# A change to a kernel

A Trainium2 kernel in raw Bass for eight cores. Each change is traced through the code before it is run; then its result is given, and at the end why.

## The inputs

From the reference program:

~~~python
kernel_name = 'mk_seq_preln_d1_jaxref_1024_9df861'
~~~

The reference program's inputs, by name, type and shape, before any split over the cores:

~~~text
L0_attn_x: float32 [4, 4096, 1024]
L0_attn_W_qkv: float32 [3072, 1024]
L0_attn_conv_w: float32 [3072, 1, 4]
L0_attn_W_z: float32 [1024, 1024]
L0_attn_W_b: float32 [16, 1024]
L0_attn_W_a: float32 [16, 1024]
L0_attn_dt_bias: float32 [16]
L0_attn_A_log: float32 [16]
L0_attn_W_out: float32 [1024, 1024]
L0_ffn_G1_R: float32 [1, 32, 4, 32]
L0_ffn_G2_R: float32 [4, 16, 1, 16]
L0_ffn_G1_I: float32 [1, 32, 4, 32]
L0_ffn_G2_I: float32 [4, 16, 1, 16]
L0_ffn_bias_real: float32 [512]
L0_ffn_bias_imag: float32 [512]
~~~

## The kernel

This version passes the check below. Parts that the changes do not touch are left out, as marked.

~~~python
import numpy as np
import contextlib
import concourse.bass as bass
import concourse.mybir as mybir
F32 = mybir.dt.float32
BF16 = mybir.dt.bfloat16
AF = mybir.ActivationFunctionType
ALU = mybir.AluOpType
H, HD, D, CDIM = 16, 64, 1024, 3072
TT = 512
SPLIT = 5
NCH = 4
MASKNEG = -57344.0
NW, ND, NP, NK = 5, 6, 7, 4
def host_prep(inputs):
    f = lambda k: np.asarray(inputs[k], np.float32)
    x = f("L0_attn_x")
    W_qkv, conv_w, W_z = f("L0_attn_W_qkv"), f("L0_attn_conv_w"), f("L0_attn_W_z")
    W_b, W_a, W_out = f("L0_attn_W_b"), f("L0_attn_W_a"), f("L0_attn_W_out")
    dtb, alog = f("L0_attn_dt_bias"), f("L0_attn_A_log")
    br, bi = f("L0_ffn_bias_real"), f("L0_ffn_bias_imag")
    wall = np.concatenate([W_qkv, W_z], 0)
# ... lines 23 to 48 left out
    bones = np.zeros((128, 8, 32), np.float32)
    bones32 = np.zeros((128, 8, 32), np.float32)
    for cc in range(8):
        for par in range(2):
            bones[par * 64:(par + 1) * 64, cc, 16 * (cc % 2) + par] = 1.0
            bones32[par * 64:(par + 1) * 64, cc, 16 + 2 * cc + par] = 1.0
    blk = np.tile(np.repeat(np.eye(64, dtype=np.float32), 2, axis=1), (1, 4))
    mrow = np.tile(np.where(np.arange(128)[None, :] < 2 * np.arange(64)[:, None],
                            np.float32(MASKNEG), np.float32(0.0)), (1, 16))
    ind16 = -np.repeat(np.eye(16, dtype=np.float32), 128, axis=1)
    def t1(G1):
        g = np.transpose(G1[0], (2, 1, 0)).reshape(4, 8, 4, 32)
        return np.repeat(g, 16, axis=1).transpose(1, 0, 2, 3).reshape(128, 512)
    def t2(G2):
        g = np.transpose(G2[:, :, 0, :], (2, 0, 1)).reshape(16, 64)
        return np.tile(g, (8, 1))
    common = dict(
        wcat=wcat, woutd=wout, wab=wab, cw=cw, prow=prow,
        sel=sel, mask32=mask32,
        bones=bones.reshape(128, 256), bonesq=(bones * 0.004096).reshape(128, 256),
        bones32=bones32.reshape(128, 256),
        i128=np.eye(128, dtype=np.float32),
        ind48=np.tile(ind16, (3, 1)),
# ... lines 72 to 79 left out
    for core in range(8):
# ... lines 81 to 86 left out
class Lane:
    def __init__(self, eng, name, sem):
        self.e = eng
        self.name = name
        self.h = sem
        self.v = 0
        self.seen = {}
    def mark(self, ins):
        ins.then_inc(self.h, 1)
        self.v += 1
        return (self, self.v)
    def need(self, *toks):
        for tok in toks:
            if tok is None:
                continue
            src, val = tok
            if val <= 0 or self.seen.get(src.name, 0) >= val:
                continue
            self.e.wait_ge(src.h, val)
            self.seen[src.name] = val
class Slot:
    def __init__(self, name, sem, begun):
        self.name = name
        self.h = sem
        self.v = 16 * begun
    def go(self, lane, out, in_):
        lane.e.dma_start(out=out, in_=in_).then_inc(self.h, 16)
        self.v += 16
        return (self, self.v)
    def gotr(self, lane, out, in_):
        lane.e.dma_start_transpose(out=out, in_=in_).then_inc(self.h, 16)
        self.v += 16
        return (self, self.v)
    @property
    def tok(self):
        return (self, self.v)
def build_program():
    nc = bass.Bass("TRN2", target_bir_lowering=False)
    es = contextlib.ExitStack()
    def din(name, shape):
        return nc.dram_tensor(name, list(shape), F32, kind="ExternalInput").ap()
    def dint(name, shape, dt):
        return nc.dram_tensor(name, list(shape), dt, kind="Internal").ap()
    d_x = din("x", [8 * TT, D])
    d_half = nc.dram_tensor("half", [1, 1], mybir.dt.int32, kind="ExternalInput").ap()
# ... lines 132 to 148 left out
    y = nc.dram_tensor("y", [SPLIT * TT, D], F32, kind="ExternalOutput").ap()
# ... lines 150 to 154 left out
    sb = lambda name, shape, dt=BF16: es.enter_context(nc.sbuf_tensor(name, shape, dt))[:]
    wout = sb("s_wout", [128, 8, 1024])
    wbig = sb("s_wbig", [128, 8, 1024])
    wr = [sb(f"s_w{i}", [128, 1024]) for i in range(NW)]
    dr = [sb(f"s_d{i}", [128, 512]) for i in range(ND)]
    lnxT = [sb(f"s_lnxT{i}", [128, 8, TT]) for i in range(2)]
# ... lines 161 to 166 left out
    qsq = sb("s_qsq", [128, 8, 128])
    eb = sb("s_eb", [128, 8, TT])
    xa = [sb(f"s_xa{i}", [128, D], F32) for i in range(2)]
    x2 = [sb(f"s_x2{i}", [128, D], F32) for i in range(3)]
    lnx = [sb(f"s_lnx{i}", [128, D]) for i in range(2)]
    ln2 = sb("s_ln2", [128, D])
    ln2T = [sb(f"s_ln2T{i}", [128, 8, 128]) for i in range(2)]
    vtok = sb("s_vtok", [128, 1024])
    ktil = sb("s_ktil", [128, 1024])
    dsb = sb("s_dsb", [128, 2048])
    o2 = dsb[:, 0:1024]
    og = sb("s_og", [128, 1024])
    gated = sb("s_gated", [128, 1024])
    rb = sb("s_rb", [128, 8, 128], F32)
    S_f = sb("s_S", [128, 512], F32)
# ... lines 182 to 184 left out
    ga = sb("s_ga", [128, 128], F32)
# ... lines 186 to 194 left out
    ssb = sb("s_ssb", [128, 128], F32)
# ... lines 196 to 202 left out
    mask32 = sb("s_mask32", [128, 32], F32)
    bones = sb("s_bones", [128, 8, 32])
    bonesq = sb("s_bonesq", [128, 8, 32])
    bones32 = sb("s_bones32", [128, 8, 32])
    i128f = sb("s_i128f", [128, 128], F32)
    i128b = sb("s_i128b", [128, 128])
    biasb = sb("s_biasb", [128, 1024])
    cst = sb("s_cst", [128, 4], F32)
    ft1 = [x2[0][:, 0:512], x2[0][:, 512:1024]]
    ft2 = [x2[1][:, 0:64], x2[1][:, 64:128]]
    facc = x2[1][:, 512:1024]
    ftmp = x2[2][:, 0:512]
    pR = [es.enter_context(nc.psum_tensor(f"pR{i}", [128, 512], F32))[:] for i in range(3)]
    pG = es.enter_context(nc.psum_tensor("pG", [128, 512], F32))[:]
    pA = es.enter_context(nc.psum_tensor("pA", [128, 1024], F32))[:]
    pB = es.enter_context(nc.psum_tensor("pB", [128, 1024], F32))[:]
    pAb = pA.bitcast(BF16)
    sems = {}
    def sem(name):
        if name not in sems:
            sems[name] = es.enter_context(nc.semaphore(name))
        return sems[name]
    def slots(name, n):
        return [Slot(f"{name}{i}", sem(f"{name}{i}"), f"{name}{i}" in begun) for i in range(n)]
    begun = set()
    def begin(eng, name, out, in_):
        eng.dma_start(out=out, in_=in_).then_inc(sem(name), 16)
        begun.add(name)
    def boot():
        for m in range(4):
            begin(nc.sync, f"qxa{m}", x2[m - 2] if m in (2, 3) else xa[m],
                  d_x[m * 128:(m + 1) * 128, :])
        begin(nc.gpsimd, "qwc0", wr[0], d_w[8])
        begin(nc.gpsimd, "qc0", wab.rearrange("p a b -> p (a b)"), d_wab)
        begin(nc.gpsimd, "qc5", i128b, d_i128)
        begin(nc.sync, "qc1", i128f, d_i128)
        begin(nc.sync, "qc2", cw.rearrange("p a b -> p (a b)"), d_cw)
        begin(nc.sync, "qc3", prow[:, 0:6], d_prow)
        begin(nc.gpsimd, "qc4", bones32.rearrange("p a b -> p (a b)"), d_bones32)
    def emit(NPRE, NOWN):
        NT = NPRE + NOWN
        P = Lane(nc.tensor, "mP", sem("mP"))
        V = Lane(nc.vector, "mV", sem("mV"))
        S = Lane(nc.scalar, "mS", sem("mS"))
        G = Lane(nc.gpsimd, "mG", sem("mG"))
        Y = Lane(nc.sync, "mY", sem("mY"))
# ... lines 249 to 259 left out
        q_rb = slots("qrb", 2)
        c_i = [6]
        def cload(lane, out, in_):
            c_i[0] += 1
            return q_c[c_i[0] - 1].go(lane, out, in_)
        def xrow(m):
            return d_x[m * 128:(m + 1) * 128, :]
        def xbuf(m):
            return x2[m - 2] if m in (2, 3) else xa[m % 2]
        xa_tok, norm_tok = {}, {}
        def x_load(m):
            if m >= 4 * NT or m in xa_tok:
                return
            Y.need(norm_tok.get(m - 4 if m in (4, 5) else m - 2))
            xa_tok[m] = q_xa[m if m in (2, 3) else m % 2].go(Y, xbuf(m), xrow(m))
# ... lines 275 to 283 left out
        for val, col in ((1e-5, 0), (1.0, 1), (1e-6, 2), (6.4e-11, 3)):
# ... lines 285 to 291 left out
        def cc_order(u):
            if u < NPRE:
                return list(range(8, 24))
            return list(range(8, 24)) + list(range(0, 8)) + list(range(24, 32))
# ... lines 296 to 312 left out
        def w_keep(i):
            u, cc = w_uses[i]
            if wscr_tok.get(cc) is None:
                Y.need(w_tok[i])
                wscr_tok[cc] = q_ws[i % NW].go(Y, wscr[cc], wr[i % NW])
# ... lines 318 to 333 left out
        def d_keep(i):
            u, cc = d_uses[i]
            if dscr_tok.get(cc) is None:
                Y.need(d_tok[i])
                dscr_tok[cc] = q_ds[i % ND].go(Y, dscr[cc], dr[i % ND])
        st_tok, tr_tok = {}, {}
        stream_done = {}
        def ln1_stats(m):
            if m >= 4 * NT:
                return
            bn = bnA[m % 2]
            V.need(xa_tok[m], norm_tok.get(m - 2))
            V.e.bn_stats(out=bn[:, 0:6], in_=xbuf(m)[:, 0:512])
            t = V.mark(V.e.bn_stats(out=bn[:, 6:12], in_=xbuf(m)[:, 512:1024]))
            V.need(t)
            st_tok[m] = V.mark(V.e.bn_aggr(out=bn[:, 12:14], in_=bn[:, 0:12]))
        def rstd(bn, tok):
            S.need(tok)
            t = S.mark(S.e.activation(out=bn[:, 14:15], in_=bn[:, 13:14], func=AF.Ln, bias=EPS5))
            S.need(t)
            return S.mark(S.e.activation(out=bn[:, 15:16], in_=bn[:, 14:15], func=AF.Exp,
                                         scale=-0.5))
        rs_tok = {}
        def ln1_rstd(m):
            if m < 4 * NT:
                rs_tok[m] = rstd(bnA[m % 2], st_tok[m])
# ... lines 360 to 385 left out
        ring_free = [None, None, None]
        ring_i = [0]
        def ring():
            i = ring_i[0] % 3
            ring_i[0] += 1
            P.need(ring_free[i])
            return i, pR[i]
# ... lines 393 to 395 left out
        def spos(u, cc):
            return (cc - 8) % 24
        def own_halo(u, cc):
            return u == NPRE > 0 and cc < 8
        def halo_in(u, E):
            k = len([cc for cc in E if not own_halo(u, cc)])
            V.need(*[conv_tok[x] for x in pre_user if x is not None])
            if k:
                p0 = spos(u, E[0])
                V.need(halo_saved[0])
                halo_tok[u] = V.mark(V.e.tensor_copy(out=pre[:, 0:k, 0:3],
                                                     in_=halo[:, p0:p0 + k, 0:3]))
        def halo_out(u, E):
            p0, k = spos(u, E[0]), len(E)
            V.need(*[evac_tok[(u, cc)] for cc in E[-2:]], halo_tok[u])
            halo_saved[0] = V.mark(V.e.tensor_copy(out=halo[:, p0:p0 + k, 0:3],
                                                   in_=pre[:, 0:k, 512:515]))
        silu_tok, ksq_tok, k2_tok, z_tok = {}, {}, {}, {}
        att_done = {}
        og_tok = {}
# ... lines 416 to 419 left out
        def proj_mm(u, cc):
            i = w_pos[(u, cc)]
            P.need(w_tok[i], *[tr_tok[4 * u + c] for c in range(4)])
            k, ps = ring()
            w = wr[i % NW]
            for dc in range(8):
                ins = P.e.matmul(ps, w[:, dc * 128:(dc + 1) * 128], lnxT[u % 2][:, dc, :],
                                 start=(dc == 0), stop=(dc == 7))
            t = P.mark(ins)
            return i, k, ps, t
# ... lines 430 to 453 left out
        def k2_flush(left):
            while len(pend_k2) > left:
                u, cc, kb = pend_k2.pop(0)
                P.need(ksq_tok[(u, cc)], gate_read[0], t_bones32)
                for c in range(4):
                    ins = P.e.matmul(pG[32 * c:32 * c + 32, 128:256], bones32[:, cc - 8, :],
                                     ksq[kb][:, c * 128:(c + 1) * 128],
                                     start=(cc == 8), stop=(cc == 15), tile_position=(0, 32 * c))
                k2_tok[(u, cc)] = ksq_user[kb] = P.mark(ins)
# ... lines 463 to 484 left out
        def zproj(u, cc):
            i, k, ps, t = proj_mm(u, cc)
            proj_tok[(u, cc)] = t
            w_keep(i)
            w_issue(i + NW)
            S.need(t, og_tok.get(4 * (u - 1 - NPRE) + 3))
            z_tok[(u, cc)] = ring_free[k] = S.mark(S.e.activation(
                out=zT[:, cc - 24, :], in_=ps, func=AF.Silu))
        gtok = {}
        A_tok = {}
        gate_free = [None]
        sA = {}
        def gates_a(u):
            P.need(*[tr_tok[4 * u + c] for c in range(4)])
            P.need(t_wab, gate_free[0])
            for dc in range(8):
                for c in range(4):
                    ins = P.e.matmul(pG[32 * c:32 * c + 32, 0:128], wab[:, dc, :],
                                     lnxT[u % 2][:, dc, c * 128:(c + 1) * 128],
                                     start=(dc == 0), stop=(dc == 7), tile_position=(0, 32 * c))
            gtok["ab"] = P.mark(ins)
# ... lines 506 to 533 left out
        def gates_b3(u):
            if u < NPRE:
                return
            G.need(sA["st"], D_tok.get(4 * (u - 2 - NPRE) + 3))
            for s3 in range(3):
                q_b3[s3].go(G, b3[u % 2][16 * s3:16 * s3 + 16, :].rearrange(
                    "h (c t) -> h c t", c=4),
                    ascr[u - NPRE][:, 0:16, s3, :].rearrange("c h t -> h c t"))
        def gates_c(u):
            S.need(k2_tok[(u, 15)])
            t = S.mark(S.e.activation(out=ga, in_=pG[:, 128:256], func=AF.Ln, bias=EPS6))
            V.need(t, A_tok[u])
            t = V.mark(V.e.scalar_tensor_tensor(out=gA, in0=ga, scalar=prow[:, 5:6], op0=ALU.mult,
                                                in1=gA, op1=ALU.add))
            gtok["At"] = t
            V.need(t)
            gtok["bias"] = V.mark(V.e.tensor_tensor(out=gcol[:, 0:1], in0=gA[:, 127:128],
                                                    in1=prow[:, 4:5], op=ALU.mult))
# ... lines 552 to 570 left out
        def gates_e(u):
            P.need(gtok["ek"], gtok["rhs"], t_i128f, t_sel)
            P.e.transpose(out=pG[:, 256:384], in_=gEK, identity=i128f)
            t = gtok["tr"] = P.mark(P.e.matmul(pG[:, 384:416], sel, rhs32, start=True, stop=True))
            V.need(t)
            V.need(*ek_done.get(u - 2, ()))
            V.e.tensor_copy(out=ekT[u % 2], in_=pG[:, 256:384])
            gate_free[0] = gtok["ekT"] = V.mark(V.e.tensor_copy(out=gam[u % 2],
                                                               in_=pG[:, 384:416]))
            ek_tok[u] = gate_free[0]
        ek_tok, ek_done = {}, {}
        eb_tok = {}
        def eb_load(u):
            if u < NPRE:
                return
            G.need(*[q.tok for q in q_e])
            G.need(oT_tok.get(4 * (u - 1 - NPRE) + 3))
            toks = []
            for par in range(2):
                src = escr[u - NPRE].rearrange("h c t -> h (c t)")[par:16:2, :]
                toks.append(q_eb[par].go(G, eb[par * 64:(par + 1) * 64, :, :],
                                         src[None, :, :].broadcast_to([64, 8, TT])))
            eb_tok[u] = toks
        psA_free = [[]]
        psB_free = [[]]
        D_tok, oT_tok = {}, {}
        i51_tok = {}
        tv, tk, P0_tok, P1_tok = {}, {}, {}, {}
        exp_tok = {}
        U_tok, S_tok, Sb_tok, Sg_tok = {}, {}, {}, {}
        ss_tok, ssb_tok, r_tok, o2_tok = {}, {}, {}, {}
        gat_tok, out_tok, x2_tok, x2ld_tok, y_tok, yst_tok = {}, {}, {}, {}, {}, {}
        qt_tok, qsq_tok = {}, {}
        norm2_tok, l2_tok, l2st_tok, l2rs_tok, ffn_tok = {}, {}, {}, {}, {}
        def i51_load(n):
            if n >= 4 * NOWN:
                return
            u, c = NPRE + n // 4, n % 4
            G.need(sA["st"], D_tok.get(n - 1), None)
            i51_tok[n] = q_i.go(G, ind51[48:51, :].rearrange("s (h t) -> s h t", h=16),
                                ascr[u - NPRE][c, 0:16, :, :].rearrange("h s t -> s h t"))
        def tvk(g):
            t, c = g // 4, g % 4
            P.need(*psA_free[0])
            P.need(t_i128b, silu_tok[(t, 23)], silu_tok[(t, 15)])
            po = post[t % 2]
            for j in range(8):
                ins = P.e.transpose(out=pAb[:, j * 128:(j + 1) * 128],
                                    in_=po[:, 16 + j, c * 128:(c + 1) * 128], identity=i128b)
            t1_ = P.mark(ins)
            for j in range(8):
                ins = P.e.transpose(out=pAb[:, 1024 + j * 128:1024 + (j + 1) * 128],
                                    in_=po[:, 8 + j, c * 128:(c + 1) * 128], identity=i128b)
            t2_ = P.mark(ins)
            e = ekT[t % 2]
            V.need(t1_, ek_tok[t], U_tok.get(g - 1))
            tv[g] = V.mark(V.e.tensor_tensor(
                out=vtok.rearrange("p (h w) -> p h w", w=64),
                in0=pAb[:, 0:1024].rearrange("p (h w) -> p h w", w=64),
                in1=e[:, 32 * c + 16:32 * c + 32, None].broadcast_to([128, 16, 64]), op=ALU.mult))
            V.need(t2_)
            tk[g] = V.mark(V.e.tensor_tensor(
                out=ktil.rearrange("p (h w) -> p h w", w=64),
                in0=pAb[:, 1024:2048].rearrange("p (h w) -> p h w", w=64),
                in1=e[:, 32 * c:32 * c + 16, None].broadcast_to([128, 16, 64]), op=ALU.mult))
            psA_free[0] = [tk[g]]
            if c == 3:
                ek_done[t] = (tk[g],)
        def decay(n, h2):
            t, c = NPRE + n // 4, n % 4
            ps, fr = (pB, psB_free) if h2 == 0 else (pA, psA_free)
            P.need(*fr[0])
            P.need(i51_tok[n], *[q.tok for q in q_b3])
            P.need(late["ind"], late["mrow"], late["b30"], late["b31"])
            ih = ind51[:, h2 * 1024:(h2 + 1) * 1024].rearrange(
                "k (ql two c) -> k two ql c", ql=4, two=2, c=128)
            for par in range(2):
                pq = ps[:, par * 512:(par + 1) * 512]
                ins = P.e.matmul(pq, b3[t % 2][:, c * 128:(c + 1) * 128], ih[:, par, :, :],
                                 start=True, stop=True)
            tok = P.mark(ins)
            D_tok[n] = tok
            S.need(tok, oT_tok.get(n - 1), ss_tok.get(n - 1))
            dd = dsb[:, h2 * 1024:(h2 + 1) * 1024]
            fr[0] = [S.mark(S.e.activation(out=dd, in_=ps, func=AF.Exp))]
            G.need(fr[0][0])
            d3 = dd.rearrange("p (a b) -> p a b", a=8)
            exp_tok[(n, h2)] = G.mark(G.e.affine_select(
                out=d3, in_=d3, pattern=[[0, 8], [1, 128]], compare_op=ALU.is_ge, fill=zero_reg,
                base=0, channel_multiplier=-1))
        def qk(n, h2):
            t, c = NPRE + n // 4, n % 4
            ps, fr = (pB, psB_free) if h2 == 0 else (pA, psA_free)
            P.need(*fr[0])
            po = post[t % 2]
            sl = slice(c * 128, (c + 1) * 128)
            P.need(silu_tok[(t, 7)])
            for ql in range(4):
                cc = h2 * 4 + ql
                for par in range(2):
                    rows = slice(par * 64, par * 64 + 64)
                    ins = P.e.matmul(ps[:, par * 512 + ql * 128:par * 512 + (ql + 1) * 128],
                                     po[rows, 8 + cc, sl], po[rows, cc, sl],
                                     start=True, stop=True, tile_position=(par * 64, 0))
            tok = P.mark(ins)
            V.need(tok, exp_tok[(n, h2)])
            dd = dsb[:, h2 * 1024:(h2 + 1) * 1024]
            (P0_tok, P1_tok)[h2][n] = V.mark(V.e.tensor_tensor(out=dd, in0=ps, in1=dd, op=ALU.mult))
            fr[0] = [V_last()]
        def V_last():
            return (V, V.v)
        def qtil(n):
            t, c = NPRE + n // 4, n % 4
            sl = slice(c * 128, (c + 1) * 128)
            V.need(*eb_tok[t])
            V.need(silu_tok[(t, 7)])
            qt_tok[n] = V.mark(V.e.tensor_tensor(out=eb[:, :, sl], in0=post[t % 2][:, 0:8, sl],
                                                 in1=eb[:, :, sl], op=ALU.mult))
            G.need(silu_tok[(t, 7)], ss_tok.get(n - 1))
            qsq_tok[n] = G.mark(G.e.tensor_tensor(out=qsq, in0=post[t % 2][:, 0:8, sl],
                                                  in1=post[t % 2][:, 0:8, sl], op=ALU.mult))
        def oT(n):
            t, c = NPRE + n // 4, n % 4
            g = 4 * t + c
            sl = slice(c * 128, (c + 1) * 128)
            P.need(*psB_free[0])
            P.need(tv[g], P0_tok[n], qt_tok[n], Sb_tok.get(g - 1))
            halves = []
            for hb in range(2):
                if hb == 1:
                    P.need(P1_tok[n])
                for h in range(8 * hb, 8 * hb + 8):
                    cc, par = h // 2, h % 2
                    col = hb * 1024 + par * 512 + ((h % 8) // 2) * 128
                    P.e.matmul(pB[par * 64:par * 64 + 64, cc * 128:(cc + 1) * 128],
                               vtok[:, h * 64:(h + 1) * 64], dsb[:, col:col + 128],
                               start=(h % 8 < 2), stop=False, tile_position=(0, par * 64))
                for h in range(8 * hb, 8 * hb + 8):
                    cc, par = h // 2, h % 2
                    rows = slice(par * 64, par * 64 + 64)
                    ins = P.e.matmul(pB[rows, cc * 128:(cc + 1) * 128],
                                     S_b[rows, cc * 64:(cc + 1) * 64], eb[rows, cc, sl],
                                     start=False, stop=(h % 8 >= 6),
                                     tile_position=(par * 64, par * 64))
                halves.append(P.mark(ins))
            oT_tok[n] = halves[1]
            V.need(z_tok[(t, 31)], gat_tok.get(n - 1))
            for hb in range(2):
                hc = slice(hb * 512, hb * 512 + 512)
                S.need(halves[hb])
                o2_tok[n] = S.mark(S.e.activation(out=o2[:, hc], in_=pB[:, hc], func=AF.Square))
                V.need(o2_tok[n])
                og_tok[n] = V.mark(V.e.tensor_tensor(
                    out=og[:, hc].rearrange("p (a b) -> p a b", a=4),
                    in0=pB[:, hc].rearrange("p (a b) -> p a b", a=4),
                    in1=zT[:, 4 * hb:4 * hb + 4, sl], op=ALU.mult))
            psB_free[0] = [o2_tok[n], og_tok[n]]
            if c == 3:
                att_done[t] = (oT_tok[n], qt_tok[n], qsq_tok[n])
        def state_decay(g):
            t, c = g // 4, g % 4
            G.need(S_tok.get(g - 1), Sb_tok.get(g - 1), ek_tok[t])
            gsl = gam[t % 2][:, 8 * c:8 * c + 8]
            S3 = S_f.rearrange("p (a b) -> p a b", a=8)
            Sg_tok[g] = G.mark(G.e.tensor_tensor(
                out=S3, in0=S3, in1=gsl[:, :, None].broadcast_to([128, 8, 64]), op=ALU.mult))
        def state(g):
            t, c = g // 4, g % 4
            n = g - 4 * NPRE
            P.need(*psA_free[0])
            P.need(tv[g], tk[g])
            for h in range(16):
                cc, par = h // 2, h % 2
                ins = P.e.matmul(pA[par * 64:par * 64 + 64, cc * 64:(cc + 1) * 64],
                                 ktil[:, h * 64:(h + 1) * 64], vtok[:, h * 64:(h + 1) * 64],
                                 start=(h < 2), stop=(h >= 14), tile_position=(0, par * 64))
            U_tok[g] = P.mark(ins)
            if c == 3 and t < NPRE:
                att_done[t] = (U_tok[g],)
            if n >= 0:
                P.need(o2_tok[n], qsq_tok[n], t_bones, t_bonesq)
                for w_, o_ in ((bones, o2.rearrange("p (a b) -> p a b", a=8)), (bonesq, qsq)):
                    for cc in (0, 2, 4, 6, 1, 3, 5, 7):
                        q0 = 32 * (cc // 2)
                        ins = P.e.matmul(pA[q0:q0 + 32, 512:640], w_[:, cc, :], o_[:, cc, :],
                                         start=(w_ is bones and cc % 2 == 0),
                                         stop=(w_ is bonesq and cc % 2 == 1),
                                         tile_position=(0, q0))
                ss_tok[n] = P.mark(ins)
            V.need(U_tok[g], Sg_tok[g])
            S_tok[g] = V.mark(V.e.tensor_tensor(out=S_f, in0=S_f, in1=pA[:, 0:512], op=ALU.add))
            fr = [S_tok[g]]
            if n >= 0:
                V.need(ss_tok[n], r_tok.get(n - 1))
                ssb_tok[n] = V.mark(V.e.tensor_copy(out=ssb, in_=pA[:, 512:640]))
                fr.append(ssb_tok[n])
            psA_free[0] = fr
            if n >= -1:
                G.need(S_tok[g], oT_tok.get(n))
                Sb_tok[g] = G.mark(G.e.tensor_copy(out=S_b, in_=S_f))
            if c == 3:
                ek_done[t] = (*ek_done[t], Sg_tok[g])
        def r_act(n):
            S.need(ssb_tok[n], q_r[0].tok, q_r[1].tok)
            t = S.mark(S.e.activation(out=ssb, in_=ssb, func=AF.Ln, scale=1.0 / 64, bias=EPS11))
            S.need(t)
            r_tok[n] = S.mark(S.e.activation(out=r32, in_=ssb, func=AF.Exp, scale=-0.5))
            G.need(r_tok[n])
            for par in range(2):
                q_r[par].go(G, rscr[n, par], r32[par:128:16, :])
        def r_load(n):
            G.need(q_r[0].tok, q_r[1].tok, gat_tok.get(n - 1))
            for par in range(2):
                q_rb[par].go(G, rb[par * 64:(par + 1) * 64, :, :],
                             rscr[n, par][None, :, :].broadcast_to([64, 8, 128]))
        def gate_out(n):
            V.need(q_rb[0].tok, q_rb[1].tok, out_tok.get(n - 1))
            gat_tok[n] = V.mark(V.e.tensor_tensor(
                out=gated.rearrange("p (a b) -> p a b", a=8),
                in0=og.rearrange("p (a b) -> p a b", a=8), in1=rb, op=ALU.mult))
        def xr_load(n):
            if n >= 4 * NOWN:
                return
            Y.need(yst_tok.get(n - 3), ffnw[0])
            x2ld_tok[n] = q_x2[n % 3].go(Y, x2[n % 3], xrow(4 * NPRE + n))
        def outproj(n):
            P.need(*psB_free[0])
            P.need(gat_tok[n], late["wout"])
            for cc in range(8):
                for hf in range(2):
                    ins = P.e.matmul(pB[:, hf * 512:(hf + 1) * 512],
                                     gated[:, cc * 128:(cc + 1) * 128],
                                     wout[:, cc, hf * 512:(hf + 1) * 512],
                                     start=(cc == 0), stop=(cc == 7))
            out_tok[n] = P.mark(ins)
            V.need(out_tok[n], x2ld_tok[n])
            x2_tok[n] = V.mark(V.e.tensor_tensor(out=x2[n % 3], in0=pB, in1=x2[n % 3], op=ALU.add))
            psB_free[0] = [x2_tok[n]]
        def ln2_stats(n):
            bn = bnB[n % 2]
            V.need(x2_tok[n], norm2_tok.get(n - 2))
            V.e.bn_stats(out=bn[:, 0:6], in_=x2[n % 3][:, 0:512])
            t = V.mark(V.e.bn_stats(out=bn[:, 6:12], in_=x2[n % 3][:, 512:1024]))
            V.need(t)
            l2st_tok[n] = V.mark(V.e.bn_aggr(out=bn[:, 12:14], in_=bn[:, 0:12]))
        def ln2_rstd(n):
            l2rs_tok[n] = rstd(bnB[n % 2], l2st_tok[n])
        def ln2_norm(n):
            bn = bnB[n % 2]
            V.need(l2rs_tok[n], l2_tok.get(n - 1))
            t = norm2_tok[n] = V.mark(V.e.tensor_scalar(
                out=ln2, in0=x2[n % 3], scalar1=bn[:, 12:13], scalar2=bn[:, 15:16],
                op0=ALU.subtract, op1=ALU.mult))
            Y.need(t, ffn_tok.get(n - 2))
            l2_tok[n] = q_tr2[n % 2].gotr(Y, ln2T[n % 2], ln2)
        xb_tok = {}
        def add_bias(n):
            G.need(norm2_tok[n], late["bias"])
            xb_tok[n] = G.mark(G.e.tensor_tensor(out=x2[n % 3], in0=x2[n % 3], in1=biasb,
                                                 op=ALU.add))
        def ffn(n):
            P.need(*psA_free[0])
            P.need(l2_tok[n], ffnw[0])
            for dg in range(8):
                for hf in range(2):
                    ins = P.e.matmul(pA[:, hf * 512:(hf + 1) * 512], ln2T[n % 2][:, dg, :],
                                     wbig[:, dg, hf * 512:(hf + 1) * 512],
                                     start=(dg == 0), stop=(dg == 7))
            ffn_tok[n] = P.mark(ins)
            V.need(ffn_tok[n], xb_tok[n])
            y_tok[n] = V.mark(V.e.tensor_tensor(out=x2[n % 3], in0=pA, in1=x2[n % 3],
                                                op=ALU.add))
            psA_free[0] = [y_tok[n]]
        def y_store(n):
            Y.need(y_tok[n])
            yst_tok[n] = q_y[n % 3].go(Y, y[n * 128:(n + 1) * 128, :], x2[n % 3])
        def unfold():
            toks = [cload(Y, ft1[0], d_t1[0]), cload(Y, ft1[1], d_t1[1]),
                    cload(Y, ft2[0], d_t2[0]), cload(Y, ft2[1], d_t2[1])]
            V.need(*toks)
            t = None
            for k in range(2):
                for rc in range(4):
                    a = ft1[k][:, rc * 128:(rc + 1) * 128]
                    for c in range(4):
                        V.need(t)
                        t = V.mark(V.e.tensor_tensor(
                            out=(facc if c == 0 else ftmp).rearrange("p (b e) -> p b e", b=32),
                            in0=a[:, c * 32:(c + 1) * 32, None].broadcast_to([128, 32, 16]),
                            in1=ft2[k][:, None, c * 16:(c + 1) * 16].broadcast_to([128, 32, 16]),
# ... lines 861 to 880 left out
        def uf(k):
            for _ in range(k):
                if unfolding[0] is not None and next(unfolding[0], "over") == "over":
                    unfolding[0] = None
# ... lines 885 to 905 left out
        S.need(t_prow)
        t = S.mark(S.e.activation(out=prow[:, 7:8], in_=prow[:, 2:3], func=AF.Exp))
        V.need(t)
        t_coef = V.mark(V.e.tensor_scalar(out=prow[:, 6:7], in0=prow[:, 7:8], scalar1=-1.0,
                                          scalar2=None, op0=ALU.mult))
        E_own = [[8, 9, 10, 11, 12, 13, 14], [15, 16, 17, 18, 19, 20, 21],
                 [22, 23, 0, 1, 2, 3, 4], [5, 6, 7]]
        ZS = list(range(24, 32))
        def late_consts():
            late["ind"] = cload(G, ind51[0:48, :], d_ind48)
            late["mrow"] = cload(G, ind51[51:115, :], d_mrow)
            late["b30"] = cload(G, b3[0][48:115, :], d_ones3)
            late["b31"] = cload(G, b3[1][48:115, :], d_ones3)
            late["bias"] = cload(G, biasb, d_bias.broadcast_to([128, 1024]))
        RATE = 3 if NPRE == 0 else 1
        for t in range(-1, NT + 1):
            for s in range(NCH):
                u = t + 1
                g = 4 * t + s
                own = NPRE <= t < NT
                att = 0 <= t < NT
                n = g - 4 * NPRE
                m = 4 * (t + 2) + s
                if n - 2 >= 4 * NOWN:
                    continue
                streaming = u < NT
                if streaming:
                    E = E_own[s] if u >= NPRE else list(range(8 + 4 * s, 12 + 4 * s))
                    Z = ZS if (u >= NPRE and s == 3) else []
                else:
                    E, Z = [], []
                E0, E, C, Z = list(E), list(E), list(E), list(Z)
                def fe(k=1):
                    for _ in range(k):
                        if E:
                            j = len(E0) - len(E)
                            proj(u, E.pop(0), j)
                            uf(RATE)
                            if not E:
                                halo_out(u, E0)
                def fc(k=1):
                    for _ in range(k):
                        if C:
                            j = len(E0) - len(C)
                            conv(u, C.pop(0), j)
                def fz(k=1):
                    for _ in range(k):
                        if Z:
                            zproj(u, Z.pop(0))
                            uf(RATE)
# ... lines 956 to 1028 left out
                if on2:
                    y_store(n2)
                if streaming and s == 3:
                    stream_done[u] = (P, P.v)
                ln1_stats(m + 1)
                if t == -1 and s == 0:
                    unfolding[0] = unfold()
                if t == -1 and s == 1:
                    late_consts()
                if t == max(NPRE - 3, -1) and s == 3:
                    late["wout"] = cload(G, wout.rearrange("p a b -> p (a b)"), d_wout)
                if t == NPRE - 2 and s == 3:
                    G.need(stream_done[NPRE - 1])
                    lhalo_tok[0] = G.mark(G.e.tensor_copy(
                        out=lhalo, in_=lnxT[(NPRE - 1) % 2][:, :, 508:512]))
        for q in (q_w + q_wc + q_ws + q_d + q_ds + q_xa + q_x2 + q_tr + q_tr2 + q_y + q_c + q_b3 + q_eb
                  + q_rb + q_e + q_r + [q_a, q_i]):
            if q.v > 0:
                Y.need(q.tok)
    for n_sem in ("mP", "mV", "mS", "mG", "mY"):
        sem(n_sem)
    es.enter_context(nc.Block())
    boot()
    half = nc.values_load(d_half, min_val=0, max_val=1,
# ... lines 1053 to 1055 left out
    with nc.Else():
        emit(SPLIT, 8 - SPLIT)
    es.close()
    return nc
from concourse.bass_utils import run_bass_kernel_spmd
# ... lines 1061 to 1066 left out
    for core in range(8):
# ... lines 1068 to 1074 left out
~~~

## The check

Each version is built for the chip and then run in the instruction-level simulator with its race detector on. The run must end, and the outputs must be finite and agree with the reference within bounds. A version can fail by a data race, a semaphore race, a deadlock, NaN or inf, wrong values, a read of memory that it has not written, or a refusal by the build. The simulator fills memory that was never written with NaN and refuses most reads of bytes that still belong to an earlier tile. The race detector takes semaphore waits and drains, with what follows from them, as order. Queue order serves between TensorE's matmuls and transposes, except in the row-tile case below; on another engine it does not order a compute instruction's write after an earlier compute instruction's read, whatever the distance. It also counts as data races, when nothing orders them, two engines on one PSUM bank and 32-partition quadrant, reads included; two matmuls from different row tiles of one tiling mode into one bank and quadrant; and two Pool instructions in which different Q7 cores both read or both write the same 16 partitions, the cores being counted from each operand's start partition. A wait on an engine's compute instruction covers its earlier compute instructions. Most reads of SBUF or PSUM bytes last written under another tensor's name are refused, padding included.

## Change 1, to the kernel above

~~~diff
--- before.py
+++ after.py
@@ -212,8 +212,9 @@
     ft2 = [x2[1][:, 0:64], x2[1][:, 64:128]]
     facc = x2[1][:, 512:1024]
     ftmp = x2[2][:, 0:512]
-    pR = [es.enter_context(nc.psum_tensor(f"pR{i}", [128, 512], F32))[:] for i in range(3)]
-    pG = es.enter_context(nc.psum_tensor("pG", [128, 512], F32))[:]
+    pRG = es.enter_context(nc.psum_tensor("pRG", [128, 2048], F32))[:]
+    pR = [pRG[:, 512 * i:512 * i + 512] for i in range(3)]
+    pG = pRG[:, 1536:2048]
     pA = es.enter_context(nc.psum_tensor("pA", [128, 1024], F32))[:]
     pB = es.enter_context(nc.psum_tensor("pB", [128, 1024], F32))[:]
     pAb = pA.bitcast(BF16)
@@ -591,12 +592,23 @@
                 toks.append(q_eb[par].go(G, eb[par * 64:(par + 1) * 64, :, :],
                                          src[None, :, :].broadcast_to([64, 8, TT])))
             eb_tok[u] = toks
-        psA_free = [[]]
-        psB_free = [[]]
+        pair = {"A": (pA, [[]]), "B": (pB, [[]]), "C": (pRG[:, 0:1024], [[]]),
+                "D": (pRG[:, 1024:2048], [[]])}
+        psA_free, psB_free = pair["A"][1], pair["B"][1]
+        N0 = 4 * (NOWN - 1)
+        spare = lnxT[NT % 2].rearrange("p a b -> p (a b)")
+        sets = {"v": (vtok, spare[:, 0:1024]), "k": (ktil, spare[:, 1024:2048]),
+                "d": (dsb, spare[:, 2048:4096]), "og": (og, wr[0]), "ga": (gated, wr[1])}
+        def buf(name, n):
+            return sets[name][1 if n > N0 and (n - N0) % 2 == 1 else 0]
+        def old(toks, n):
+            if n <= N0:
+                return toks.get(n - 1)
+            return toks.get(n - 2) if n > N0 + 1 else stream_done[NT - 1]
         D_tok, oT_tok = {}, {}
         i51_tok = {}
         tv, tk, P0_tok, P1_tok = {}, {}, {}, {}
-        exp_tok = {}
+        exp_tok, Uo_tok = {}, {}
         U_tok, S_tok, Sb_tok, Sg_tok = {}, {}, {}, {}
         ss_tok, ssb_tok, r_tok, o2_tok = {}, {}, {}, {}
         gat_tok, out_tok, x2_tok, x2ld_tok, y_tok, yst_tok = {}, {}, {}, {}, {}, {}
@@ -623,14 +635,15 @@
                                     in_=po[:, 8 + j, c * 128:(c + 1) * 128], identity=i128b)
             t2_ = P.mark(ins)
             e = ekT[t % 2]
-            V.need(t1_, ek_tok[t], U_tok.get(g - 1))
+            n = g - 4 * NPRE
+            V.need(t1_, ek_tok[t], old(Uo_tok, n))
             tv[g] = V.mark(V.e.tensor_tensor(
-                out=vtok.rearrange("p (h w) -> p h w", w=64),
+                out=buf("v", n).rearrange("p (h w) -> p h w", w=64),
                 in0=pAb[:, 0:1024].rearrange("p (h w) -> p h w", w=64),
                 in1=e[:, 32 * c + 16:32 * c + 32, None].broadcast_to([128, 16, 64]), op=ALU.mult))
             V.need(t2_)
             tk[g] = V.mark(V.e.tensor_tensor(
-                out=ktil.rearrange("p (h w) -> p h w", w=64),
+                out=buf("k", n).rearrange("p (h w) -> p h w", w=64),
                 in0=pAb[:, 1024:2048].rearrange("p (h w) -> p h w", w=64),
                 in1=e[:, 32 * c:32 * c + 16, None].broadcast_to([128, 16, 64]), op=ALU.mult))
             psA_free[0] = [tk[g]]
@@ -650,8 +663,8 @@
                                  start=True, stop=True)
             tok = P.mark(ins)
             D_tok[n] = tok
-            S.need(tok, oT_tok.get(n - 1), ss_tok.get(n - 1))
-            dd = dsb[:, h2 * 1024:(h2 + 1) * 1024]
+            S.need(tok, old(oT_tok, n), old(ss_tok, n))
+            dd = buf("d", n)[:, h2 * 1024:(h2 + 1) * 1024]
             fr[0] = [S.mark(S.e.activation(out=dd, in_=ps, func=AF.Exp))]
             G.need(fr[0][0])
             d3 = dd.rearrange("p (a b) -> p a b", a=8)
@@ -674,7 +687,7 @@
                                      start=True, stop=True, tile_position=(par * 64, 0))
             tok = P.mark(ins)
             V.need(tok, exp_tok[(n, h2)])
-            dd = dsb[:, h2 * 1024:(h2 + 1) * 1024]
+            dd = buf("d", n)[:, h2 * 1024:(h2 + 1) * 1024]
             (P0_tok, P1_tok)[h2][n] = V.mark(V.e.tensor_tensor(out=dd, in0=ps, in1=dd, op=ALU.mult))
             fr[0] = [V_last()]
         def V_last():
@@ -689,11 +702,13 @@
             G.need(silu_tok[(t, 7)], ss_tok.get(n - 1))
             qsq_tok[n] = G.mark(G.e.tensor_tensor(out=qsq, in0=post[t % 2][:, 0:8, sl],
                                                   in1=post[t % 2][:, 0:8, sl], op=ALU.mult))
-        def oT(n):
+        def oT(n, pr="B"):
             t, c = NPRE + n // 4, n % 4
             g = 4 * t + c
             sl = slice(c * 128, (c + 1) * 128)
-            P.need(*psB_free[0])
+            ps, fr = pair[pr]
+            P.need(*fr[0])
+            o2 = buf("d", n)
             P.need(tv[g], P0_tok[n], qt_tok[n], Sb_tok.get(g - 1))
             halves = []
             for hb in range(2):
@@ -702,29 +717,29 @@
                 for h in range(8 * hb, 8 * hb + 8):
                     cc, par = h // 2, h % 2
                     col = hb * 1024 + par * 512 + ((h % 8) // 2) * 128
-                    P.e.matmul(pB[par * 64:par * 64 + 64, cc * 128:(cc + 1) * 128],
-                               vtok[:, h * 64:(h + 1) * 64], dsb[:, col:col + 128],
+                    P.e.matmul(ps[par * 64:par * 64 + 64, cc * 128:(cc + 1) * 128],
+                               buf("v", n)[:, h * 64:(h + 1) * 64], o2[:, col:col + 128],
                                start=(h % 8 < 2), stop=False, tile_position=(0, par * 64))
                 for h in range(8 * hb, 8 * hb + 8):
                     cc, par = h // 2, h % 2
                     rows = slice(par * 64, par * 64 + 64)
-                    ins = P.e.matmul(pB[rows, cc * 128:(cc + 1) * 128],
+                    ins = P.e.matmul(ps[rows, cc * 128:(cc + 1) * 128],
                                      S_b[rows, cc * 64:(cc + 1) * 64], eb[rows, cc, sl],
                                      start=False, stop=(h % 8 >= 6),
                                      tile_position=(par * 64, par * 64))
                 halves.append(P.mark(ins))
             oT_tok[n] = halves[1]
-            V.need(z_tok[(t, 31)], gat_tok.get(n - 1))
+            V.need(z_tok[(t, 31)], old(gat_tok, n))
             for hb in range(2):
                 hc = slice(hb * 512, hb * 512 + 512)
                 S.need(halves[hb])
-                o2_tok[n] = S.mark(S.e.activation(out=o2[:, hc], in_=pB[:, hc], func=AF.Square))
+                o2_tok[n] = S.mark(S.e.activation(out=o2[:, hc], in_=ps[:, hc], func=AF.Square))
                 V.need(o2_tok[n])
                 og_tok[n] = V.mark(V.e.tensor_tensor(
-                    out=og[:, hc].rearrange("p (a b) -> p a b", a=4),
-                    in0=pB[:, hc].rearrange("p (a b) -> p a b", a=4),
+                    out=buf("og", n)[:, hc].rearrange("p (a b) -> p a b", a=4),
+                    in0=ps[:, hc].rearrange("p (a b) -> p a b", a=4),
                     in1=zT[:, 4 * hb:4 * hb + 4, sl], op=ALU.mult))
-            psB_free[0] = [o2_tok[n], og_tok[n]]
+            fr[0] = [o2_tok[n], og_tok[n]]
             if c == 3:
                 att_done[t] = (oT_tok[n], qt_tok[n], qsq_tok[n])
         def state_decay(g):
@@ -734,37 +749,38 @@
             S3 = S_f.rearrange("p (a b) -> p a b", a=8)
             Sg_tok[g] = G.mark(G.e.tensor_tensor(
                 out=S3, in0=S3, in1=gsl[:, :, None].broadcast_to([128, 8, 64]), op=ALU.mult))
-        def state(g):
+        def state(g, pr="A"):
             t, c = g // 4, g % 4
             n = g - 4 * NPRE
-            P.need(*psA_free[0])
+            ps, fr_ = pair[pr]
+            P.need(*fr_[0])
             P.need(tv[g], tk[g])
             for h in range(16):
                 cc, par = h // 2, h % 2
-                ins = P.e.matmul(pA[par * 64:par * 64 + 64, cc * 64:(cc + 1) * 64],
-                                 ktil[:, h * 64:(h + 1) * 64], vtok[:, h * 64:(h + 1) * 64],
+                ins = P.e.matmul(ps[par * 64:par * 64 + 64, cc * 64:(cc + 1) * 64],
+                                 buf("k", n)[:, h * 64:(h + 1) * 64], buf("v", n)[:, h * 64:(h + 1) * 64],
                                  start=(h < 2), stop=(h >= 14), tile_position=(0, par * 64))
-            U_tok[g] = P.mark(ins)
+            U_tok[g] = Uo_tok[n] = P.mark(ins)
             if c == 3 and t < NPRE:
                 att_done[t] = (U_tok[g],)
             if n >= 0:
                 P.need(o2_tok[n], qsq_tok[n], t_bones, t_bonesq)
-                for w_, o_ in ((bones, o2.rearrange("p (a b) -> p a b", a=8)), (bonesq, qsq)):
+                for w_, o_ in ((bones, buf("d", n)[:, 0:1024].rearrange("p (a b) -> p a b", a=8)), (bonesq, qsq)):
                     for cc in (0, 2, 4, 6, 1, 3, 5, 7):
                         q0 = 32 * (cc // 2)
-                        ins = P.e.matmul(pA[q0:q0 + 32, 512:640], w_[:, cc, :], o_[:, cc, :],
+                        ins = P.e.matmul(ps[q0:q0 + 32, 512:640], w_[:, cc, :], o_[:, cc, :],
                                          start=(w_ is bones and cc % 2 == 0),
                                          stop=(w_ is bonesq and cc % 2 == 1),
                                          tile_position=(0, q0))
                 ss_tok[n] = P.mark(ins)
             V.need(U_tok[g], Sg_tok[g])
-            S_tok[g] = V.mark(V.e.tensor_tensor(out=S_f, in0=S_f, in1=pA[:, 0:512], op=ALU.add))
+            S_tok[g] = V.mark(V.e.tensor_tensor(out=S_f, in0=S_f, in1=ps[:, 0:512], op=ALU.add))
             fr = [S_tok[g]]
             if n >= 0:
                 V.need(ss_tok[n], r_tok.get(n - 1))
-                ssb_tok[n] = V.mark(V.e.tensor_copy(out=ssb, in_=pA[:, 512:640]))
+                ssb_tok[n] = V.mark(V.e.tensor_copy(out=ssb, in_=ps[:, 512:640]))
                 fr.append(ssb_tok[n])
-            psA_free[0] = fr
+            fr_[0] = fr
             if n >= -1:
                 G.need(S_tok[g], oT_tok.get(n))
                 Sb_tok[g] = G.mark(G.e.tensor_copy(out=S_b, in_=S_f))
@@ -784,28 +800,29 @@
                 q_rb[par].go(G, rb[par * 64:(par + 1) * 64, :, :],
                              rscr[n, par][None, :, :].broadcast_to([64, 8, 128]))
         def gate_out(n):
-            V.need(q_rb[0].tok, q_rb[1].tok, out_tok.get(n - 1))
+            V.need(q_rb[0].tok, q_rb[1].tok, old(out_tok, n))
             gat_tok[n] = V.mark(V.e.tensor_tensor(
-                out=gated.rearrange("p (a b) -> p a b", a=8),
-                in0=og.rearrange("p (a b) -> p a b", a=8), in1=rb, op=ALU.mult))
+                out=buf("ga", n).rearrange("p (a b) -> p a b", a=8),
+                in0=buf("og", n).rearrange("p (a b) -> p a b", a=8), in1=rb, op=ALU.mult))
         def xr_load(n):
             if n >= 4 * NOWN:
                 return
             Y.need(yst_tok.get(n - 3), ffnw[0])
             x2ld_tok[n] = q_x2[n % 3].go(Y, x2[n % 3], xrow(4 * NPRE + n))
-        def outproj(n):
-            P.need(*psB_free[0])
+        def outproj(n, pr="B"):
+            ps, fr = pair[pr]
+            P.need(*fr[0])
             P.need(gat_tok[n], late["wout"])
             for cc in range(8):
                 for hf in range(2):
-                    ins = P.e.matmul(pB[:, hf * 512:(hf + 1) * 512],
-                                     gated[:, cc * 128:(cc + 1) * 128],
+                    ins = P.e.matmul(ps[:, hf * 512:(hf + 1) * 512],
+                                     buf("ga", n)[:, cc * 128:(cc + 1) * 128],
                                      wout[:, cc, hf * 512:(hf + 1) * 512],
                                      start=(cc == 0), stop=(cc == 7))
             out_tok[n] = P.mark(ins)
             V.need(out_tok[n], x2ld_tok[n])
-            x2_tok[n] = V.mark(V.e.tensor_tensor(out=x2[n % 3], in0=pB, in1=x2[n % 3], op=ALU.add))
-            psB_free[0] = [x2_tok[n]]
+            x2_tok[n] = V.mark(V.e.tensor_tensor(out=x2[n % 3], in0=ps, in1=x2[n % 3], op=ALU.add))
+            fr[0] = [x2_tok[n]]
         def ln2_stats(n):
             bn = bnB[n % 2]
             V.need(x2_tok[n], norm2_tok.get(n - 2))
@@ -828,19 +845,20 @@
             G.need(norm2_tok[n], late["bias"])
             xb_tok[n] = G.mark(G.e.tensor_tensor(out=x2[n % 3], in0=x2[n % 3], in1=biasb,
                                                  op=ALU.add))
-        def ffn(n):
-            P.need(*psA_free[0])
+        def ffn(n, pr="A"):
+            ps, fr = pair[pr]
+            P.need(*fr[0])
             P.need(l2_tok[n], ffnw[0])
             for dg in range(8):
                 for hf in range(2):
-                    ins = P.e.matmul(pA[:, hf * 512:(hf + 1) * 512], ln2T[n % 2][:, dg, :],
+                    ins = P.e.matmul(ps[:, hf * 512:(hf + 1) * 512], ln2T[n % 2][:, dg, :],
                                      wbig[:, dg, hf * 512:(hf + 1) * 512],
                                      start=(dg == 0), stop=(dg == 7))
             ffn_tok[n] = P.mark(ins)
             V.need(ffn_tok[n], xb_tok[n])
-            y_tok[n] = V.mark(V.e.tensor_tensor(out=x2[n % 3], in0=pA, in1=x2[n % 3],
+            y_tok[n] = V.mark(V.e.tensor_tensor(out=x2[n % 3], in0=ps, in1=x2[n % 3],
                                                 op=ALU.add))
-            psA_free[0] = [y_tok[n]]
+            fr[0] = [y_tok[n]]
         def y_store(n):
             Y.need(y_tok[n])
             yst_tok[n] = q_y[n % 3].go(Y, y[n * 128:(n + 1) * 128, :], x2[n % 3])
@@ -918,7 +936,7 @@
             late["b31"] = cload(G, b3[1][48:115, :], d_ones3)
             late["bias"] = cload(G, biasb, d_bias.broadcast_to([128, 1024]))
         RATE = 3 if NPRE == 0 else 1
-        for t in range(-1, NT + 1):
+        for t in range(-1, NT - 1):
             for s in range(NCH):
                 u = t + 1
                 g = 4 * t + s
@@ -1041,6 +1059,65 @@
                     G.need(stream_done[NPRE - 1])
                     lhalo_tok[0] = G.mark(G.e.tensor_copy(
                         out=lhalo, in_=lnxT[(NPRE - 1) % 2][:, :, 508:512]))
+        pair["C"][1][0] = [x for f in ring_free[0:2] for x in (f if isinstance(f, list) else [f])]
+        f = ring_free[2]
+        pair["D"][1][0] = [*(f if isinstance(f, list) else [f]), gate_free[0]]
+        r_act(N0 - 1)
+        ln2_rstd(N0 - 2)
+        for n in range(N0, N0 + 4):
+            g = n + 4 * NPRE
+            more = n < N0 + 3
+            if n == N0:
+                tvk(g)
+                r_load(n - 1)
+                ln2_norm(n - 2)
+                decay(n, 0)
+                qtil(n)
+                decay(n, 1)
+                i51_load(n + 1)
+                add_bias(n - 2)
+                qk(n, 0)
+                qk(n, 1)
+            else:
+                r_load(n - 1)
+            state_decay(g)
+            xr_load(n)
+            oT(n, "C")
+            if more:
+                tvk(g + 1)
+            state(g, "D")
+            r_act(n)
+            if more:
+                decay(n + 1, 0)
+            gate_out(n - 1)
+            outproj(n - 1, "C")
+            if more:
+                qtil(n + 1)
+                decay(n + 1, 1)
+                if n < N0 + 2:
+                    i51_load(n + 2)
+            ln2_stats(n - 1)
+            if more:
+                qk(n + 1, 0)
+            ffn(n - 2, "D")
+            y_store(n - 2)
+            if more:
+                qk(n + 1, 1)
+            ln2_rstd(n - 1)
+            ln2_norm(n - 1)
+            add_bias(n - 1)
+        n = N0 + 3
+        r_load(n)
+        ffn(n - 1, "D")
+        y_store(n - 1)
+        gate_out(n)
+        outproj(n, "C")
+        ln2_stats(n)
+        ln2_rstd(n)
+        ln2_norm(n)
+        add_bias(n)
+        ffn(n, "A")
+        y_store(n)
         for q in (q_w + q_wc + q_ws + q_d + q_ds + q_xa + q_x2 + q_tr + q_tr2 + q_y + q_c + q_b3 + q_eb
                   + q_rb + q_e + q_r + [q_a, q_i]):
             if q.v > 0:
~~~

### Trace

1. The diff, in order.
- PSUM: `pR0..2` and `pG` become slices of one `pRG` [128,2048] F32.
- `pair` maps A=pA, B=pB, C=pRG 0:1024 and D=pRG 1024:2048, each with a free list. `N0 = 4*(NOWN-1)`.
- `spare` is `lnxT[NT%2]`. `sets`, `buf` and `old` choose buffers and waits.
- `tvk`, `decay`, `qk`, `oT`, `state`, `gate_out` and `outproj` take buffers from `buf`; `oT`, `state`, `outproj` and `ffn` take their banks from `pair`.
- The loop now stops after t=NT-2. A hand-written tail emits n = N0..N0+3 and then drains the last stage.

2. Space and shapes. PSUM is pRG 4 banks + pA 2 + pB 2 = 8 banks, as before. Each 512-column slice is one 2 KiB bank, so every matmul still lands in one bank. `spare` has 8*512 = 4096 bf16 columns: v 0:1024, k 1024:2048, d 2048:4096. `wr[0]` and `wr[1]` are [128,1024] bf16, like og and gated. No SBUF is added, and all engines may use these operands.

3. Who last used `spare` and the `wr` pair? The last streamed chunk is NT-1, which reads `lnxT[(NT-1)%2]`; `lnxT[NT%2]` belongs to chunk NT-2. For n=N0+1, `old` returns `stream_done[NT-1]`, set at t=NT-2, s=3, which the shortened loop still reaches. That P token covers earlier matmuls, and `proj_mm` waited on `w_tok` and `tr_tok`, so the loading DMAs are ordered too. `w_keep` stores only until `wscr_tok` exists, which is an earlier chunk; `w_issue` is left out. Nothing printed breaks these new names.

4. Do C and D start free? C takes `ring_free[0:2]`; D takes `ring_free[2]` and `gate_free[0]`, the V copy out of pG in `gates_e`. oT then sets C to [o2, og], outproj waits on that and leaves x2_tok, and the next oT waits on x2_tok. State leaves [S_tok, ssb_tok] in D, ffn waits, and the next state waits on y_tok. `fr_[0] = fr` stores into the shared list. The chains hold. The evacuation code of `proj` and `conv` is left out.

5. vtok and ktil. At N0, `old(Uo_tok,N0)` is Uo_tok[N0-1]. At N0+1 it is stream_done, at N0+2 Uo_tok[N0], at N0+3 Uo_tok[N0+1]. Each is emitted earlier, and U comes after oT on P, so both readers are covered.

6. dsb. decay(N0) waits on oT_tok[N0-1] and ss_tok[N0-1]. decay(N0+2) is emitted in trip N0+1 and waits on oT and ss of N0. The o2 half is 0:1024 of the same buffer, whose first half of weights has been read by `halves[0]`. This closes.

7. Loads. i51_load(N0+1) follows decay(N0,1), i51_load(N0+2) follows decay(N0+1,1) in trip N0, and i51_load(N0+3) comes in trip N0+1; each waits on the D_tok before it. xr_load(N0) waits on the store of N0-3, and xr_load(N0+1) on that of N0-2, issued in trip N0. i51_load(N0), eb_load(NT-1) and gates_e(NT-1) must come from loop lines left out.

8. og, first tail trip. The order is `oT(n, "C")`, `tvk(g + 1)`, `state(g, "D")`, `r_act(n)`, `decay(n + 1, 0)`, then `gate_out(n - 1)`. Here n=N0, so gate_out(N0-1) comes after oT(N0). Which buffers do they use? `buf` gives set 1 only if `n > N0` and the difference is odd. For N0 it is set 0, for N0-1 also set 0: both are `og`.

9. Does a wait hold the oT(N0) write back? Its line is `V.need(z_tok[(t, 31)], old(gat_tok, n))`, and old(gat_tok,N0) is `gat_tok.get(N0-1)`. The tail assigns that entry only later, so the result is None and `need` skips it. Could the loop have emitted gate_out(N0-1) already? r_act(N0-1) is emitted right after the loop and r_load(N0-1) in trip N0, so its rb values do not exist until then. The og data of N0-1 is thus overwritten before its reader runs.

10. Is that reader at least ordered after the new og write? gate_out(N0-1) waits on q_rb (derived from r of N0-1) and out_tok[N0-2], all older. Between the og write and it, V waits on the P transposes of tvk(N0+1), whose own V wait is P1_tok[N0], before og; on U_tok and ss_tok of N0, whose P side waits on tv[N0], tk[N0], the old contents of D and o2_tok[N0] (ScalarE); and on Sg_tok and r_tok[N0-1]. None of these follows og_tok[N0]. So V writes og and later reads it with queue order alone. The Trainium skill's Vector engine page states that the drain does not make a same-engine read-after-write safe, though it also measures that one intervening operation removes the stale read. The detector is described as taking waits and drains as order, and the kernel itself puts V waits on distant V writes, as with `ek_tok[t]` in tvk.

11. Later og trips. N0+1 writes wr[0] and gate_out(N0) reads set 0, which is the right data. oT(N0+2) waits on gat_tok[N0], emitted in trip N0+1, and oT(N0+3) on gat_tok[N0+1]. Only the seam at N0 is wrong. Gated: gate_out(N0) waits on out_tok[N0-1], emitted in trip N0; gate_out(N0+1) on stream_done. Good.

12. ln2T, ln2, rb, ssb and qsq. ln2_norm(N0-1) follows ffn(N0-2) and waits on ffn_tok[N0-3] for its slot. r_load(n) waits on gat_tok[n-1], and state(n)'s ssb copy waits on r_tok[n-1]. qtil(n+1) waits on ss_tok[n]. All tokens come from instructions emitted earlier, so no cycle of waits shows.

13. Weighing. The seam fault is certain: output tile N0-1 is built from the attention output of tile N0, under the wrong scale, which would end as wrong values. The same access is a V read of og with no semaphore behind the V write in oT(N0), and the detector would meet that before the outputs are compared. The forecast is a data race on `og` between oT(N0) and gate_out(N0-1), with wrong values as the alternative if queue order is accepted for that pair.

Verdict before the run: it fails with a data race (chance of passing: 4 in 100).

### Result

The version failed with a data race.

~~~text
RaceCondition: Single-core race (core 0)
READ(s_og) without proper synchronization with prior op WRITE(s_og) which is DVE instruction #612, but this READ is only synchronized with DVE instructions through #611.
Prior Instruction I-8547 : DVE TensorTensor out=[dt.bfloat16@s_og_set:[[1024, 128], [1, 512]]] in=[dt.float32@pRG_set:[[2048, 128], [1, 512]], dt.bfloat16@s_zT_set:[[4096, 128], [512, 4], [1, 128]]] op=AluOpType.mult  update:S[mV]++1
Current Instruction I-8632 : DVE TensorTensor out=[dt.bfloat16@s_gated_set:[[1024, 128], [1, 1024]]] in=[dt.bfloat16@s_og_set:[[1024, 128], [1, 1024]], dt.float32@s_rb_set:[[1024, 128], [1, 1024]]] op=AluOpType.mult  update:S[mV]++1
~~~

## Trying a fix

Steps 8 to 10 found this: DVE #612 (I-8547) is the `og` write of oT(N0) from `pRG`, and I-8632 is gate_out(N0-1). A repair must keep tile N0-1 intact, so `og` alternates from N0 on; a bare wait would only order wrong data.

~~~diff
--- before.py
+++ after.py
@@ -730,5 +730,6 @@
                 halves.append(P.mark(ins))
             oT_tok[n] = halves[1]
-            V.need(z_tok[(t, 31)], old(gat_tok, n))
+            V.need(z_tok[(t, 31)], gat_tok.get(n - 1 if n < N0 else n - 2),
+                   stream_done[NT - 1] if n == N0 else None)
             for hb in range(2):
                 hc = slice(hb * 512, hb * 512 + 512)
@@ -737,5 +738,5 @@
                 V.need(o2_tok[n])
                 og_tok[n] = V.mark(V.e.tensor_tensor(
-                    out=buf("og", n)[:, hc].rearrange("p (a b) -> p a b", a=4),
+                    out=buf("og", n + 1)[:, hc].rearrange("p (a b) -> p a b", a=4),
                     in0=ps[:, hc].rearrange("p (a b) -> p a b", a=4),
                     in1=zT[:, 4 * hb:4 * hb + 4, sl], op=ALU.mult))
@@ -804,5 +805,5 @@
             gat_tok[n] = V.mark(V.e.tensor_tensor(
                 out=buf("ga", n).rearrange("p (a b) -> p a b", a=8),
-                in0=buf("og", n).rearrange("p (a b) -> p a b", a=8), in1=rb, op=ALU.mult))
+                in0=buf("og", n + 1).rearrange("p (a b) -> p a b", a=8), in1=rb, op=ALU.mult))
         def xr_load(n):
             if n >= 4 * NOWN:
~~~

With `n + 1`, oT(N0) and oT(N0+2) write `wr[0]`, while N0-1, N0+1 and N0+3 use `og`. N0 waits on `stream_done[NT - 1]`; later tiles wait on gat_tok of n-2, already assigned. Each gate_out read follows its og write through ssb_tok, r_tok and the rb loads. No space is added. `wr[0]` is taken one tile earlier, and left-out weight code or a later seam may hide another fault, but passing is likelier. Chance of passing: 77 in 100.

The patched version passed the check.

The run confirms the cause. The patch cures the fault: tile N0-1's product now survives until `gate_out(N0-1)` reads it. The tail keeps its order and overlap. For N0 the wait on `gat_tok.get(n - 2)` is harmless beside `stream_done[NT - 1]`. That `wr[0]` is free for tile N0 rests in part on left-out weight code. The patched version was not run on a chip. No other place to mend shows.

## Why change 1 failed

The rule that decides the case is the check's: on VectorE only waits or drains, with what follows from them, order a read after a write. The data needs more than that, since a wait on the overwriting product would satisfy the rule and still deliver the wrong tile.

Before the change `oT(n)` waited on `gat_tok.get(n - 1)`, and likely the loop emitted `gate_out(n-1)` first, in lines left out. One `og` buffer then sufficed. In the tail `oT(N0)` comes before `gate_out(N0-1)`, so the lookup gives None while both tiles still use `og`.

A chip would be harmed: by the code's program order, tile N0-1's attention output is lost (not run).

The trace in hindsight. Steps 8 to 10 decided it, and they hold. The result settles step 10's doubt: queue order does not serve this pair on VectorE, despite the intervening instructions. Step 13's second consequence, wrong values for tile N0-1, has the same cause, and the patched version does not have it. Steps 3, 4 and 7 leaned on left-out lines (`w_issue`, `proj`, `conv` and the loop body); the patched version keeps those orders, with the alternation of `og` moved by one tile and the waits of `oT` changed to match.

To carry over. When an unrolled tail moves a producer ahead of the previous tile's consumer, check the first trip by hand: whether the two tiles use different buffers, and whether the token guarding the overwrite already exists when `.get` looks it up.
